# A change to a kernel

A Trainium2 kernel in raw Bass. Each change is traced through the code before it is run; then its result is given, and at the end why.

## The inputs

From the reference program:

~~~python
kernel_name = 'mk_seq_postln_d2_jaxref_r8_50f977'
~~~

The reference program's inputs, by name, type and shape:

~~~text
L0_attn_x: float32 [8, 512, 128]
L0_attn_Wq: float32 [128, 128]
L0_attn_Wm: float32 [128, 128]
L0_attn_W1: float32 [128, 256]
L0_attn_W2: float32 [256, 128]
L0_attn_g1: float32 [128]
L0_attn_b1: float32 [128]
L0_attn_g2: float32 [128]
L0_attn_b2: float32 [128]
L0_ffn_router_w: float32 [64, 128]
L0_ffn_w_gate: float32 [64, 128, 96]
L0_ffn_w_up: float32 [64, 128, 96]
L0_ffn_w_down: float32 [64, 96, 128]
L0_ffn_ws_gate_up: float32 [128, 192]
L0_ffn_ws_down: float32 [96, 128]
L1_attn_ln_w: float32 [128]
L1_attn_ln_b: float32 [128]
L1_attn_Wh: float32 [128, 512]
L1_attn_bh: float32 [512]
L1_attn_Wqk: float32 [128, 128]
L1_attn_bqk: float32 [128]
L1_attn_qk_w: float32 [4, 128]
L1_attn_qk_b: float32 [4, 128]
L1_attn_rel_table: float32 [32]
L1_attn_Wout: float32 [256, 128]
L1_attn_bout: float32 [128]
L1_ffn_Wg: float32 [8, 128]
L1_ffn_W1: float32 [8, 512, 128]
L1_ffn_b1: float32 [8, 512]
L1_ffn_Wo: float32 [128, 256]
L1_ffn_bo: float32 [128]
~~~

## The kernel

This version passes the check below. Parts that the changes do not touch are left out, as marked.

~~~python
import numpy as np
import concourse.bass as bass
from concourse import mybir
from contextlib import ExitStack
F32 = mybir.dt.float32
F32R = mybir.dt.float32r
I32 = mybir.dt.int32
U32 = mybir.dt.uint32
ALU = mybir.AluOpType
ACT = mybir.ActivationFunctionType
AX = mybir.AxisListType
P = 128
B, L, D = 8, 512, 128
# ... lines 14 to 19 left out
E0, K0N, F0, CAP = 64, 8, 96, 64
EP = E0 // 2
EP_EARLY = 12
EQ = E0 // 2
EPH = EP // 2
EARLY_OUT = 9
ROW = D + E0
NKEY = T * K0N
# ... lines 28 to 41 left out
def bcast_last(ap, n):
    shape = list(ap.shape) + [n]
    return ap.unsqueeze(len(shape) - 1).broadcast_to(shape)
# ... lines 45 to 65 left out
class StageA:
    N = B
    N_WEIGHTS = 10
    def __init__(self, sb, sem, where):
# ... lines 70 to 72 left out
        k("Wq", [P, D]); k("Wm", [P, D]); k("W1", [P, 2 * D]); k("W2", [P, 2, D]); k("rw", [E0, D]); k("rwT", [P, E0])
# ... lines 74 to 78 left out
        for u in range(2):
            k(f"x{u}", [P, NT * D]); k(f"r{u}", [P, NT * D]); k(f"xw{u}", [P, NT, ROW]); k(f"ex{u}", [P, NT * E0]); k(f"lg{u}", [P, NT * E0])
# ... lines 81 to 84 left out
        k("top", [P, NT, 8]); k("zap", [P, NT * E0]); k("mask", [P, 2, NT, 2, 4, EQ]); k("maskT", [P, 2, L], F32R); k("esum", [P, NT])
        self.s = {n: sem("a_" + n) for n in """weights consts setup_pe setup_act setup_dve
            xT_mm xT_sb q_mm negq eq q_sb feat_sb featT_mm featT_sb kv_mm kvs_sb num_mm z_step msg_sb msgT_mm msgT_sb
            hT_mm m2_mm hT_sb var_m gm_sb l_mm var_l gl_sb var_eps rstd r_step add st3 mv3 rstd3_step
            x1_sb x1T_mm x1T_kept lgt_mm lg_sb pick d_sb ex_sb mask_sb w_sb maskT_mm maskT_sb rank_mm key_sb""".split()}
        self.x_loaded = [sem(f"a_x_loaded{u}") for u in range(2)]
        self.xw_stored = [sem(f"a_xw_stored{u}") for u in range(2)]
# ... lines 92 to 98 left out
    def ahead(self, n):
        return 0 < n < self.N and n - 1 not in self.EVENTS
    def stored(self, eng):
        for u in range(2):
            eng.wait_ge(self.xw_stored[u], 32 * PAIRS)
# ... lines 104 to 164 left out
    def store(self, sp, n):
        u, at = n % 2, self.seq(n)
        xw = self.b[f"xw{u}"]
        sp.wait_ge(self.s["x1_sb"], n + 1)
        sp.wait_ge(self.s["w_sb"], n + 1)
        sp.dma_start(self.table_view[at], xw[:, :, :]).then_inc(self.xw_stored[u], 16)
        sp.dma_start(self.base_rows[:, at], xw[:, :, 0:D]).then_inc(self.xw_stored[u], 16)
    def pool(self, pool, between):
        g, b, s = self.nc.gpsimd, self.b, self.s
        for k in range(self.N + 3):
# ... lines 175 to 187 left out
            if 0 <= n < self.N:
                pool.wait_ge(s["var_m"], n + 1)
                pool.wait_ge(s["var_l"], n + 1)
# ... lines 191 to 205 left out
    def act(self, act):
        a, b, s, bank = self.nc.scalar, self.b, self.s, self.bank
        def setup_transposed():
# ... lines 209 to 211 left out
            a.copy(b["rwT"][:, :], bank[5][:, 0:E0]).then_inc(s["setup_act"], 1)
# ... lines 213 to 215 left out
        def square_sums(name, src, at):
            for j in range(NT):
                c = slice(j * D, (j + 1) * D)
# ... lines 219 to 225 left out
        def read_q(n):
            act.wait_ge(s["q_mm"], n + 1)
            if n:
                act.wait_ge(s["feat_sb"], n)
            a.activation(b["e"][:, :], bank[2][:, :], ACT.Relu, scale=-1.0).then_inc(s["negq"], 1)
            if n:
                act.wait_ge(s["kv_mm"], n)
            else:
                act.wait_ge(s["consts"], self.consts_q)
            a.copy(b["q"][:, :, 0:D], bank[2][:, :].rearrange("p (j d) -> p j d", d=D)).then_inc(s["q_sb"], 1)
        def exponential(n):
            act.wait_ge(s["negq"], n + 1)
            a.activation(b["e"][:, :], b["e"][:, :], ACT.Exp, scale=-1.0).then_inc(s["eq"], 1)
        copy_xT(0)
        read_q(0)
        exponential(0)
        for k in range(self.N + 3):
            if k == 0:
                setup_transposed()
            n = k - 1
            if 0 <= n < self.N:
                act.wait_ge(s["hT_mm"], 2 * n + 1)
                if n:
                    act.wait_ge(s["l_mm"], n)
                a.activation(b["hT"][:, 0, :], bank[5][:, :], ACT.Relu).then_inc(s["hT_sb"], 1)
                act.wait_ge(s["hT_mm"], 2 * n + 2)
                a.activation(b["hT"][:, 1, :], bank[6][:, :], ACT.Relu).then_inc(s["hT_sb"], 1)
            n = k
            if n < self.N:
                act.wait_ge(s["featT_mm"], n + 1)
                if n:
                    act.wait_ge(s["num_mm"], n)
                a.copy(b["featT"][:, :], bank[1][:, :]).then_inc(s["featT_sb"], 1)
                if n == 0:
                    setup_folded()
            n = k - 1
            if 0 <= n < self.N:
                act.wait_ge(s["m2_mm"], n + 1)
                if n:
                    act.wait_ge(s["var_eps"], n)
                square_sums("sq", bank[3], 0).then_inc(s["var_m"], 1)
            if self.ahead(k + 1):
                copy_xT(k + 1)
            n = k - 3
            if 0 <= n < self.N:
                act.wait_ge(s["d_sb"], n + 1)
                a.activation(b[f"ex{n % 2}"][:, :], b[f"ex{n % 2}"][:, :], ACT.Exp).then_inc(s["ex_sb"], 1)
            n = k - 1
            if 0 <= n < self.N:
                act.wait_ge(s["l_mm"], n + 1)
                act.wait_ge(s["var_m"], n + 1)
                square_sums("sq", bank[4], NT).then_inc(s["var_l"], 1)
            n = k - 2
            if 0 <= n < self.N:
                act.wait_ge(s["rstd3_step"], 4 * n + 4)
                if n >= 2:
                    act.wait_ge(self.xw_stored[n % 2], 32 * (n // 2))
                for j in range(NT):
                    ins = a.activation(b[f"xw{n % 2}"][:, j, 0:D], b[f"r{n % 2}"][:, j * D:(j + 1) * D], ACT.Identity,
                                       scale=b["rstd3"][:, j:j + 1], bias=b["nmu"][:, j:j + 1])
                ins.then_inc(s["x1_sb"], 1)
            for i in self.EVENTS.get(k, ()):
                act.wait_ge(s["maskT_mm"], i + 1)
                if i >= 2:
                    act.wait_ge(s["key_sb"], 2)
                a.copy(b["maskT"][:, i % 2, :], bank[0 if i == 3 else 1][:, :]).then_inc(s["maskT_sb"], 1)
            n = k - 2
            if 0 <= n < self.N:
                at = self.seq(n)
                act.wait_ge(s["x1T_mm"], n + 1)
                a.copy(self.x1T_all[:, at * L:(at + 1) * L], bank[0][:, :]).then_inc(s["x1T_kept"], 1)
            if k + 1 < self.N and not self.ahead(k + 1):
                copy_xT(k + 1)
            if self.ahead(k + 1):
                read_q(k + 1)
            n = k
            if n < self.N:
                act.wait_ge(s["msgT_mm"], n + 1)
                if n:
                    act.wait_ge(s["m2_mm"], n)
                a.copy(b["msgT"][:, :], bank[0][:, :]).then_inc(s["msgT_sb"], 1)
            if k + 1 < self.N:
                if not self.ahead(k + 1):
                    read_q(k + 1)
                exponential(k + 1)
            n = k - 2
            if 0 <= n < self.N:
                act.wait_ge(s["lgt_mm"], n + 1)
                if n >= 2:
                    act.wait_ge(s["mask_sb"], n - 1)
                a.copy(b[f"lg{n % 2}"][:, :], bank[5][:, 0:NT * E0]).then_inc(s["lg_sb"], 1)
    def dve(self, dve):
        v, b, s, bank, pair = self.nc.vector, self.b, self.s, self.bank, self.pair
        def setup():
            dve.wait_ge(s["weights"], 16 * self.N_WEIGHTS)
            v.tensor_reduce(b["wmu"][:, 0:1], b["Wm"][:, :], AX.X, ALU.add)
            v.tensor_reduce(b["wmu"][:, 1:3], b["W2"][:, :, :], AX.X, ALU.add).then_inc(s["setup_dve"], 1)
            dve.wait_ge(s["setup_dve"], 1)
            v.tensor_scalar(b["wmu"][:, 0:3], b["wmu"][:, 0:3], 1.0 / D, None, ALU.mult).then_inc(s["setup_dve"], 1)
            dve.wait_ge(s["setup_dve"], 2)
            v.tensor_scalar(b["Wmc"][:, :], b["Wm"][:, :], b["wmu"][:, 0:1], None, ALU.subtract)
            for name in ("g1", "g2"):
                v.tensor_scalar(b[name][:, :], b[name][:, :], 0.5, None, ALU.mult)
            for h in range(2):
                ins = v.tensor_scalar(b["W2c"][:, h, :], b["W2"][:, h, :], b["wmu"][:, 1 + h:2 + h], None, ALU.subtract)
            ins.then_inc(s["setup_dve"], 1)
        def by_half(ap):
# ... lines 333 to 339 stand in the diff
                dve.wait_ge(s["setup_dve"], 3)
            v.tensor_tensor(b["g" + name][:, :].rearrange("p (j d) -> p j d", d=D), src[:, :].rearrange("p (j d) -> p j d", d=D),
                            bcast_mid(g[:, :], NT), ALU.mult).then_inc(s[f"g{name}_sb"], 1)
        for k in range(self.N + 3):
            n = k
            if n < self.N:
                dve.wait_ge(s["eq"], n + 1)
                if n:
                    dve.wait_ge(s["kv_mm"], n)
                v.scalar_tensor_tensor(out=b["feat"][:, :], in0=bank[2][:, :], scalar=0.0, in1=b["e"][:, :], op0=ALU.max, op1=ALU.add).then_inc(s["feat_sb"], 1)
                if n == 0:
                    setup()
                    dve.wait_ge(s["consts"], self.consts_first)
            n = k - 2
            if 0 <= n < self.N:
                r = b[f"r{n % 2}"]
                dve.wait_ge(s["add"], 2 * n + 2)
                for j in range(NT):
                    ins = v.bn_stats(b["st3"][:, 6 * j:6 * j + 6], r[:, j * D:(j + 1) * D])
                ins.then_inc(s["st3"], 1)
            m = k - 3
            if 0 <= m < self.N:
                lg, ex = b[f"lg{m % 2}"][:, :].rearrange("p (j e) -> p j e", e=E0), b[f"ex{m % 2}"][:, :].rearrange("p (j e) -> p j e", e=E0)
                zap = b["zap"][:, :].rearrange("p (j e) -> p j e", e=E0)
            def aggregate():
                dve.wait_ge(s["st3"], n + 1)
                if n:
                    dve.wait_ge(s["rstd3_step"], 4 * n)
                for j in range(NT):
                    ins = v.bn_aggr(b["mv3"][:, 2 * j:2 * j + 2], b["st3"][:, 6 * j:6 * j + 6])
                ins.then_inc(s["mv3"], 1)
            def pick_top():
                dve.wait_ge(s["lg_sb"], m + 1)
                for j in range(NT):
                    ins = v.max(b["top"][:, j, :], lg[:, j, :])
                ins.then_inc(s["pick"], 1)
            def from_top():
                v.tensor_tensor(ex, lg, bcast_last(b["top"][:, :, 0], E0), ALU.subtract).then_inc(s["d_sb"], 1)
            def strike():
                for j in range(NT):
                    ins = v.match_replace(zap[:, j, :], b["top"][:, j, :], lg[:, j, :], NEG)
                ins.then_inc(s["pick"], 1)
            if k < self.N:
                if 0 <= m < self.N:
                    pick_top()
                if 0 <= n < self.N:
                    aggregate()
            else:
                if 0 <= n < self.N:
                    aggregate()
                if 0 <= m < self.N:
                    pick_top()
            if 0 <= m < self.N:
                dve.wait_ge(s["pick"], 5 * m + 1)
                if m < self.N - 1:
                    from_top()
                strike()
            n = k
            if n < self.N:
                dve.wait_ge(s["kv_mm"], n + 1)
                if n:
                    dve.wait_ge(s["num_mm"], n)
                v.tensor_tensor(b["kvs"][:, 0:D], bank[7][:, 0:D], b["headmask"][:, 0:D], ALU.mult)
                v.tensor_scalar(b["kvs"][:, D:D + H0], b["headmask"][:, D:D + H0], bank[7][:, D:D + 1], None, ALU.mult).then_inc(s["kvs_sb"], 1)
            if 0 <= m < self.N:
                dve.wait_ge(s["pick"], 5 * m + 2)
                mask = b["mask"][:, m // 4, :, :, m % 4, :]
                v.tensor_tensor(mask, by_half(zap), by_half(lg), ALU.not_equal).then_inc(s["mask_sb"], 1)
                if m == self.N - 1:
                    from_top()
            n = k - 1
            if 0 <= n < self.N:
                gain("m", n)
            if 0 <= m < self.N:
                dve.wait_ge(s["ex_sb"], m + 1)
                dve.wait_ge(s["mask_sb"], m + 1)
                v.tensor_tensor(by_half(ex), by_half(ex), mask, ALU.mult).then_inc(s["pick"], 1)
            if 0 <= n < self.N:
                gain("l", n)
            if 0 <= m < self.N:
                dve.wait_ge(s["pick"], 5 * m + 3)
                v.tensor_reduce(b["esum"][:, :], ex, AX.X, ALU.add).then_inc(s["pick"], 1)
                dve.wait_ge(s["pick"], 5 * m + 4)
                v.reciprocal(b["esum"][:, :], b["esum"][:, :]).then_inc(s["pick"], 1)
                dve.wait_ge(s["pick"], 5 * m + 5)
                if m >= 2:
                    dve.wait_ge(self.xw_stored[m % 2], 32 * (m // 2))
                v.tensor_tensor(b[f"xw{m % 2}"][:, :, D:ROW], ex, bcast_last(b["esum"][:, :], E0), ALU.mult).then_inc(s["w_sb"], 1)
            n = k
            if n < self.N:
                num = pair[3][:, :, 0:2 * (D + H0)].rearrange("p b (t c) -> p b t c", c=D + H0)
                msg = b["msg"][:, :].rearrange("p (b t c) -> p b t c", b=2, t=2)
                dve.wait_ge(s["num_mm"], n + 1)
                v.tensor_scalar(b["z"][:, :, :, :], num[:, :, :, D:D + H0], ATTN_EPS, None, ALU.add).then_inc(s["z_step"], 1)
                dve.wait_ge(s["z_step"], 2 * n + 1)
                v.reciprocal(b["z"][:, :, :, :], b["z"][:, :, :, :]).then_inc(s["z_step"], 1)
                dve.wait_ge(s["z_step"], 2 * n + 2)
                if n:
                    dve.wait_ge(s["msgT_mm"], n)
                for x in range(2):
                    ins = v.tensor_tensor(msg[:, x].rearrange("p t (h c) -> p t h c", c=DH), num[:, x, :, 0:D].rearrange("p t (h c) -> p t h c", c=DH),
                                          bcast_last(b["z"][:, x], DH), ALU.mult)
                ins.then_inc(s["msg_sb"], 1)
            n = k - 1
            def add_norms():
                r = b[f"r{n % 2}"]
                dve.wait_ge(s["rstd"], n + 1)
                dve.wait_ge(s["r_step"], n + 1)
                for name, at in (("m", 0), ("l", NT)):
                    dve.wait_ge(s[f"g{name}_sb"], n + 1)
                    if name == "l":
                        dve.wait_ge(s["add"], 2 * n + 1)
                    for j in range(NT):
                        c = slice(j * D, (j + 1) * D)
                        ins = v.scalar_tensor_tensor(out=r[:, c], in0=b["g" + name][:, c], scalar=b["rstd"][:, at + j:at + j + 1], in1=r[:, c], op0=ALU.mult, op1=ALU.add)
                    ins.then_inc(s["add"], 1)
            if k < self.N and k in self.EVENTS:
                self.write_keys(dve, self.EVENTS[k][0])
            if 0 <= n < self.N:
                add_norms()
            if k >= self.N and k in self.EVENTS:
                self.write_keys(dve, self.EVENTS[k][0])
    def write_keys(self, dve, i):
        v, b, s, bank = self.nc.vector, self.b, self.s, self.bank
        part, h = self.event(i)
        if i == 0:
            dve.wait_ge(s["consts"], self.consts_all)
        dve.wait_ge(s["rank_mm"], i + 1)
        at = h * 2 * L + part * L
        v.scalar_tensor_tensor(out=self.keyT[:, at:at + L], in0=bank[6 if i == 3 else 2][:, :], scalar=b["offs"][:, part:part + 1],
                               in1=b["maskT"][:, h, :].bitcast(F32), op0=ALU.add, op1=ALU.mult).then_inc(s["key_sb"], 1)
    def pe(self, pe):
        t, b, s, bank, pair, ident = self.nc.tensor, self.b, self.s, self.bank, self.pair, self.ident
        def transposes(dst, src):
            for j in range(NT):
                ins = t.transpose(dst[:, j * P:(j + 1) * P], src(j), ident[:, :])
            return ins
        def tile(name):
            return lambda j: b[name][:, j * D:(j + 1) * D]
        def x_transpose(n):
            self.wait_x(pe, n)
            transposes(bank[1], tile(f"x{n % 2}")).then_inc(s["xT_mm"], 1)
        def setup_transposes():
            pe.wait_ge(s["weights"], 16 * self.N_WEIGHTS)
            t.transpose(bank[4][:, 0:D], b["Wm"][:, :], ident[:, :]).then_inc(s["setup_pe"], 1)
            t.transpose(bank[5][:, 0:E0], b["rw"][:, :], ident[0:E0, 0:E0]).then_inc(s["setup_pe"], 1)
        def setup_fold():
            pe.wait_ge(s["setup_act"], 1)
            t.matmul(bank[4][:, 2 * D:4 * D], b["WmT"][:, :], b["W1"][:, :], start=True, stop=True).then_inc(s["setup_pe"], 1)
        def unread(count, dst):
            for _ in range(count):
                t.matmul(dst[:, 0:D], b["Wq"][:, :], b["Wq"][:, :], start=True, stop=True)
        pe.wait_ge(self.ident_ready, 1)
        x_transpose(0)
        def q_products(n):
            pe.wait_ge(s["xT_sb"], n + 1)
            if not self.ahead(n) and n:
                pe.wait_ge(s["key_sb"], 1)
            for j in range(NT):
                ins = t.matmul(bank[2][:, j * D:(j + 1) * D], b["xT"][:, j * P:(j + 1) * P], b["Wq"][:, :], start=True, stop=True)
            ins.then_inc(s["q_mm"], 1)
        q_products(0)
        setup_transposes()
        for k in range(self.N + 3):
            n = k - 1
            if 0 <= n < self.N:
                pe.wait_ge(s["msgT_sb"], n + 1)
                if n == 0:
                    pe.wait_ge(s["setup_act"], 3)
                    pe.wait_ge(s["setup_dve"], 3)
                if n >= 2:
                    pe.wait_ge(s["lg_sb"], n - 1)
                for h in range(2):
# ... lines 513 to 518 stand in the diff
            n = k
            if n < self.N:
                pe.wait_ge(s["feat_sb"], n + 1)
                transposes(bank[1], tile("feat")).then_inc(s["featT_mm"], 1)
                pe.wait_ge(s["q_sb"], n + 1)
                for j in range(NT):
                    ins = t.matmul(bank[7][:, 0:D + 1], b["feat"][:, j * D:(j + 1) * D], b["q"][:, j, 0:D + 1], start=(j == 0), stop=(j == NT - 1))
                ins.then_inc(s["kv_mm"], 1)
                if n == 0:
                    setup_fold()
                if self.ahead(k + 1):
                    pe.wait_ge(s["featT_sb"], n + 1)
                    x_transpose(k + 1)
            n = k - 1
            if 0 <= n < self.N:
# ... lines 534 to 539 stand in the diff
                ins.then_inc(s["l_mm"], 1)
            for i in self.EVENTS.get(k, ()):
                part, h = self.event(i)
                if i == 2:
                    unread(6, bank[1])
                pe.wait_ge(s["mask_sb"], 4 * part + 4)
                if k < self.N:
                    pe.wait_ge(s["featT_sb"], k + 1)
                transposes(bank[0 if i == 3 else 1], lambda j: b["mask"][:, part, j, h, :, :].rearrange("p u e -> p (u e)")).then_inc(s["maskT_mm"], 1)
            n = k
            if n < self.N:
                pe.wait_ge(s["featT_sb"], n + 1)
                pe.wait_ge(s["kvs_sb"], n + 1)
                for j in range(NT):
                    w = D + H0
                    ins = t.matmul(pair[3][:, j // 2, (j % 2) * w:(j % 2 + 1) * w], b["featT"][:, j * P:(j + 1) * P], b["kvs"][:, :], start=True, stop=True)
                ins.then_inc(s["num_mm"], 1)
                if self.ahead(k + 1):
# ... lines 558 to 565 stand in the diff
                pe.wait_ge(s["maskT_sb"], 1)
                x_transpose(k + 1)
            for i in self.EVENTS.get(k, ()):
                part, h = self.event(i)
                pe.wait_ge(s["maskT_sb"], i + 1)
                if i == 0:
                    pe.wait_ge(s["consts"], self.consts_all)
                if i == 1:
                    pe.wait_ge(s["key_sb"], 1)
                rank = bank[6 if i == 3 else 2]
                t.matmul(rank[:, :], b["one_r"][:, :], b["tok_r"][:, :], start=True, stop=False)
                if h:
                    t.matmul(rank[:, :], b["blk_r"][:, :], b["maskT"][:, 0, :], start=False, stop=False)
                t.matmul(rank[:, :], b["tri_r"][:, :], b["maskT"][:, h, :], start=False, stop=True).then_inc(s["rank_mm"], 1)
            n = k
# ... lines 581 to 586 stand in the diff
                    q_products(k + 1)
            n = k - 2
            if 0 <= n < self.N:
                at = self.seq(n)
                pe.wait_ge(s["x1T_kept"], n + 1)
                if k - 1 >= self.N:
                    pe.wait_ge(s["lg_sb"], n)
                if n == 0:
                    pe.wait_ge(s["setup_act"], 2)
                for j in range(NT):
                    ins = t.matmul(bank[5][:, j * E0:(j + 1) * E0], self.x1T_all[:, at * L + j * P:at * L + (j + 1) * P], b["rwT"][:, :], start=True, stop=True)
                ins.then_inc(s["lgt_mm"], 1)
class StageC:
    def __init__(self, nc, sb, sem):
        self.nc = nc
        keep = {}
        def k(name, shape, dt=F32):
            keep[name] = sb("c_" + name, shape, dt)
        k("rows", [NROWS, D]); k("cols", [P, NROWS]); k("whqk", [P, 2 * HID + QK])
        k("wh_hi", [P, 2 * HID + QK], F32R); k("wh_lo", [P, 2 * HID + QK], F32R)
        k("bias_row", [1, 2 * HID + QK]); k("last", [1, P]); k("shift", [P, P])
        k("quadw", [P, 2]); k("quadb", [P, 2])
        k("biasT", [P, P]); k("ltmask", [P, P]); k("rel", [1, 64]); k("ext", [1, 64])
        k("wout", [P, 2, D]); k("wo", [P, H1]); k("woT", [P, 2, D])
        k("bout_bc", [P, D]); k("bo_bc", [P, D]); k("wg8", [E1, D]); k("wg8c", [E1, D]); k("wgT", [P, E1])
        k("wg_hl", [P, 2 * E1], F32R)
        k("w1n", [P, 4 * E1, D]); k("w127", [P, 4 * E1])
        k("mhalf", [P, NT]); k("eps", [P, NT])
        self.k = keep
        self.sem = sem
        self.setup_loaded = sem("c_setup_loaded")
        self.setup_skew = sem("c_setup_skew")
        self.setup_pool = sem("c_setup_pool")
        self.act_setup = sem("c_setup_act")
        self.setup_cols = sem("c_setup_cols")
        self.w1_loaded = sem("c_w1_loaded")
        self.n_loads = 18
    def buffers(self, sb):
        b = {}
        def k(name, shape, dt=F32):
            b[name] = sb("c_" + name, shape, dt)
        k("c", [P, NT, K0N * D]); k("y", [P, NT * D])
        k("w1_hi", [P, E1, 2 * H1], F32R); k("w1_lo", [P, E1, 2 * H1], F32R)
        for u in range(2):
            k(f"x2{u}", [P, NT * D]); k(f"z{u}", [P, NT * D]); k(f"x3{u}", [P, NT * D])
            k(f"x3h{u}", [P, L], F32R); k(f"x3l{u}", [P, L], F32R)
            k(f"outb{u}", [P, NT * D]); k(f"sgt{u}", [P, L]); k(f"sg{u}", [P, 2, H1])
            k(f"acc{u}", [P, NT, H1]); k(f"comb{u}", [P, NT * E1]); k(f"csum{u}", [P, NT])
# ... lines 635 to 645 left out
        k("esum", [P, NT]); k("den", [P, NT])
# ... lines 647 to 737 left out
        t, k, bank = self.nc.tensor, self.k, self.bank
# ... lines 739 to 745 left out
    def setup_pe_fold(self, pe):
        t, k, bank = self.nc.tensor, self.k, self.bank
        pe.wait_ge(self.setup_pool, self.pool_shift)
        for dst, c in ((bank[7][:, 0:2 * HID], slice(0, 2 * HID)), (bank[3][:, 384:384 + QK], slice(2 * HID, 2 * HID + QK))):
# ... lines 750 to 753 left out
        a, k, bank = self.nc.scalar, self.k, self.bank
# ... lines 755 to 759 left out
        a, k, bank = self.nc.scalar, self.k, self.bank
# ... lines 761 to 806 left out
    def store_out(self, sp, f, u, half):
        dst = self.out_view[f] if isinstance(f, int) else self.out_view[bass.ds(f, 1)].rearrange("o p j d -> (o p) j d")
        src = self.b[f"outb{u}"][:, :].rearrange("p (j d) -> p j d", d=D)
        j = slice(2 * half, 2 * half + 2)
        sp.dma_start(dst[:, j, :], src[:, j, :]).then_inc(self.out_stored[u], 16)
    def pool(self, pool):
        g, b, s, k = self.nc.gpsimd, self.b, self.s, self.k
        def rstd(name, n, step, at, done, j=slice(0, NT), padded=False):
# ... lines 815 to 821 left out
        def rstd_f(t, half):
            n = 2 * t + (half + 1)
            rstd("f", n, "rf_step", n, "rs_f", slice(2 * half, 2 * half + 2), padded=last(t) and half == 1)
# ... lines 825 to 839 left out
        def body(pool, ur, ua, r=None, a=None, f=None, t=None):
# ... lines 841 to 868 left out
            if r is not None:
# ... lines 870 to 892 left out
                g.tensor_tensor(x2, y3d, bcast_last(mean, D), ALU.subtract).then_inc(s["rz_step"], 1)
                pool.wait_ge(s["rz_step"], at + 5)
                g.tensor_tensor(x2, x2, bcast_last(rs, D), ALU.mult).then_inc(s["rz_step"], 1)
# ... lines 896 to 904 left out
    def act(self, act):
        a_, b, s, k, bank = self.nc.scalar, self.b, self.s, self.k, self.bank
        cols, SIG = k["cols"], ACT.Sigmoid
        X, Y, Z = bank[5], bank[6], bank[7]
# ... lines 909 to 916 left out
        def make_z(r, ur):
            act.wait_ge(s["rz_step"], 9 * r + 2)
            for j in range(NT):
                c = slice(j * D, (j + 1) * D)
                ins = a_.activation(b[f"z{ur}"][:, c], b["y"][:, c], ACT.Identity, scale=b["rq"][:, j:j + 1], bias=b["nm"][:, j:j + 1])
            ins.then_inc(s["z"], 1)
        def first_pass(r, ur, ua):
            act.wait_ge(s["zT_mm"], 1)
            a_.copy(b["zh"][0:P - 1, :], X[0:P - 1, :]).then_inc(s["zh"], 1)
# ... lines 926 to 958 left out
        def body(act, ur, ua, r=None, a=None, f=None, t=None):
# ... lines 960 to 965 left out
            for q in range(2 * E1):
                if f is not None:
                    sig(f, q)
                if a is not None and q == AT["gate"]:
                    act.wait_ge(s["gate_mm"], 3 * a + 1)
                    gate(a, 0, X)
# ... lines 972 to 975 left out
                if a is not None:
                    if q == AT["zT"]:
                        act.wait_ge(s["zT_mm"], a + 1)
                        a_.copy(b["zh"][0:P - 1, :], X[0:P - 1, :]).then_inc(s["zh"], 1)
# ... lines 980 to 993 left out
                    if q == AT["gate2"]:
                        act.wait_ge(s["gate_mm"], 3 * a + 3)
                        gate(a, 2, X)
                    if q == AT["kT"]:
                        act.wait_ge(s["kT_mm"], a + 1)
                        a_.copy(b["kT"][:, :], X[:, 0:3 * P]).then_inc(s["kT"], 1)
# ... lines 1000 to 1016 left out
    def dve(self, dve):
        v, b, s, k, bank = self.nc.vector, self.b, self.s, self.k, self.bank
        cols = k["cols"]
        X, Y, Z = bank[5], bank[6], bank[7]
# ... lines 1021 to 1076 left out
        def states(a):
            kv1, kv2 = Z[:, HID:2 * HID], X[:, 0:HID]
# ... lines 1079 to 1102 left out
        def half_sum(t, ut, half):
            csum, T = b[f"csum{ut}"], bank[4]
            at = 5 * t + 3 * half
            if half == 0:
                v.tensor_reduce(csum[:, :], b[f"comb{ut}"][:, :].rearrange("p (j e) -> p j e", e=E1), AX.X, ALU.add).then_inc(s["bo4"], 1)
# ... lines 1108 to 1112 left out
            for j in tiles:
                c = slice(j * D, (j + 1) * D)
# ... lines 1115 to 1117 left out
            c = slice(2 * half * D, 2 * (half + 1) * D)
# ... lines 1119 to 1122 left out
            if last(t) and half == 1:
                pad_variance("f", 2 * t + 2, "rf_step", slice(2, 4))
# ... lines 1125 to 1128 left out
        def gating(a, ua, step):
# ... lines 1130 to 1134 left out
            if step == 1:
                dve.wait_ge(s["lg_mm"], a + 1)
                v.memset(self.landing(), 0.0)
                ins = v.tensor_reduce(t3(lg), Z[:, 256:256 + 2 * n].rearrange("p (j h e) -> p j e h", h=2, e=E1), AX.X, ALU.add)
# ... lines 1139 to 1144 left out
            elif step == 3:
                ins = v.tensor_tensor(t3(b["dif"][:, :]), t3(lg), bcast_last(top[:, :, 0], E1), ALU.subtract)
# ... lines 1147 to 1152 left out
            elif step == 6:
                v.tensor_tensor(mask, b["zap"][:, :], lg, ALU.not_equal)
                dve.wait_ge(s["sig_d"], a + 1)
                ins = v.reciprocal(inv, b["s2"][:, :])
            elif step == 7:
                ins = v.tensor_tensor(b["s1"][:, :], b["s1"][:, :], inv, ALU.mult)
            elif step == 8:
                v.tensor_reduce(zsum[:, 0:NT], s1, AX.X, ALU.add)
                ins = v.tensor_tensor(em, b["s1"][:, :], mask, ALU.mult)
            elif step == 9:
                ins = v.tensor_reduce(b["esum"][:, :], t3(em), AX.X, ALU.add)
            elif step == 10:
                ins = v.scalar_tensor_tensor(out=b["den"][:, :], in0=zsum[:, 0:NT], scalar=1e-9, in1=b["esum"][:, :], op0=ALU.mult, op1=ALU.add)
            elif step == 11:
                ins = v.reciprocal(b["den"][:, :], b["den"][:, :])
            elif step == 12:
                ins = v.tensor_tensor(t3(b[f"comb{ua}"][:, :]), t3(em), bcast_last(b["den"][:, :], E1), ALU.mult)
            ins.then_inc(s["gate_step"], 1)
        def first_pass(r, ua):
            dve.wait_ge(s["zh"], 1)
            v.tensor_tensor(b["zl"][0:P - 1, :], X[0:P - 1, :], b["zh"][0:P - 1, :].bitcast(F32), ALU.subtract).then_inc(s["zl"], 1)
# ... lines 1174 to 1179 left out
            v.tensor_tensor(t_, X[:, :].rearrange("p (j i) -> p j i", i=P), bcast_mid(k["biasT"][:, :], NT), ALU.add).then_inc(s["t1"], 1)
# ... lines 1181 to 1202 left out
            pad_variance("a", 1, "rs_step", slice(0, NT))
# ... lines 1204 to 1209 left out
        def body(dve, ur, ua, r=None, a=None, f=None, t=None):
# ... lines 1211 to 1214 left out
            for q in range(2 * E1):
# ... lines 1216 to 1219 left out
                if a is not None and q == AT["x3"]:
                    dve.wait_ge(s["rs_a"], a + 1)
                    norm("a", b[f"x3{ua}"], X, b["rs_a"], s["x3"])
# ... lines 1223 to 1228 left out
                if a is not None:
                    if q == AT["zT"]:
                        dve.wait_ge(s["zh"], a + 1)
                        v.tensor_tensor(b["zl"][0:P - 1, :], X[0:P - 1, :], b["zh"][0:P - 1, :].bitcast(F32), ALU.subtract).then_inc(s["zl"], 1)
                    if q == AT["gate"]:
                        prod(a, 0, X, b["gateT"][:, 0, :])
# ... lines 1235 to 1238 left out
                    if q == AT["gate2"]:
                        prod(a, 2, X, b["gateT"][:, 1, :])
                    if q == AT["sim"]:
                        dve.wait_ge(s["diag_mm"], 2 * a + 1)
                        t_, ml = b["t"][:, :, :], Y[:, :].rearrange("p (j i) -> p j i", i=P)
                        v.tensor_tensor(t_, X[:, :].rearrange("p (j i) -> p j i", i=P), bcast_mid(k["biasT"][:, :], NT), ALU.add).then_inc(s["t1"], 1)
# ... lines 1245 to 1256 left out
                    if q == AT["w"]:
                        dve.wait_ge(s["w_mm"], a + 1)
                        v.memset(self.landing(), 0.0)
                        stats("a", X, a + 1)
# ... lines 1261 to 1272 left out
    def pe(self, pe):
        t, b, s, k, bank = self.nc.tensor, self.b, self.s, self.k, self.bank
        X, Y, Z = bank[5], bank[6], bank[7]
# ... lines 1276 to 1293 left out
        def up(f, uf, q):
# ... lines 1295 to 1297 left out
            for x, freed in ((0, s["g0"]), (1, s["g"])):
# ... lines 1299 to 1301 left out
                tok = slice(j * P, (j + 1) * P)
                split3(self.pair[q % 2][:, x, :], b[f"x3h{uf}"][:, tok], b[f"x3l{uf}"][:, tok], b["w1_hi"][:, e, :], b["w1_lo"][:, e, :]).then_inc(s["u_mm"], 1)
        def half_transposes(n, un, half):
# ... lines 1305 to 1307 left out
            for x in range(2):
                for h in range(2):
                    c = slice((2 * x + h) * P, (2 * x + h + 1) * P)
                    ins = t.transpose(bank[4][:, c], b[f"acc{un}"][:, 2 * half + x, h * P:(h + 1) * P], ident[:, :])
            ins.then_inc(s["accT_mm"], 1)
        def half_output(n, un, half):
            pe.wait_ge(s["accT"], 2 * n + (half + 1))
            for x in range(2):
                j = 2 * half + x
                for h in range(2):
                    c = slice((2 * x + h) * P, (2 * x + h + 1) * P)
                    ins = t.matmul(bank[4][:, j * D:(j + 1) * D], b["accT"][:, c], k["woT"][:, h, :], start=(h == 0), stop=(h == 1))
            ins.then_inc(s["out_mm"], 1)
        def first_pass(ua):
            zh, zl, hi, lo = b["zh"], b["zl"], k["wh_hi"], k["wh_lo"]
            fill(40)
            for j in range(NT):
                pe.wait_ge(s["z"], j + 1)
                ins = t.transpose(X[:, j * P:(j + 1) * P], b[f"z{ua}"][:, j * D:(j + 1) * D], ident[:, :])
# ... lines 1327 to 1331 left out
            for j in (2, 3, 0, 1):
                dst = bank[2 + j // 2][:, (j % 2) * HID:(j % 2 + 1) * HID]
                tok = slice(j * P, (j + 1) * P)
# ... lines 1335 to 1341 left out
            for j in range(NT):
                tok = slice(j * P, (j + 1) * P)
                ins = t.matmul(X[:, tok], b["qk"][:, tok], b["qq"][:, tok], start=True, stop=True)
# ... lines 1345 to 1347 left out
            for j in range(NT):
                tok = slice(j * P, (j + 1) * P)
                ins = t.matmul(Y[:, tok], b["lk"][:, tok], b["lq"][:, tok], start=True, stop=True)
            ins.then_inc(s["diag_mm"], 1)
            for j in range(NT - 1):
                tok = slice(j * P, (j + 1) * P)
# ... lines 1354 to 1360 left out
            t.matmul(X[:, 0:HID], b["kT"][:, 2 * P:3 * P], b["v"][:, 2, :], start=True, stop=True).then_inc(s["kv_mm"], 1)
# ... lines 1362 to 1377 left out
        def attend(a, h, dst):
            c = slice(h * P, (h + 1) * P)
# ... lines 1380 to 1383 left out
            for j in range(1, NT):
                tok = slice(j * P, (j + 1) * P)
# ... lines 1386 to 1392 left out
        def logits(a, ua):
            pe.wait_ge(s["x3l"], a + 1)
            xh, xl = b[f"x3h{ua}"], b[f"x3l{ua}"]
            for j in range(NT):
                tok = slice(j * P, (j + 1) * P)
# ... lines 1398 to 1401 left out
        def body(pe, ur, ua, r=None, a=None, f=None, t=None):
# ... lines 1403 to 1409 left out
            for q in range(2 * E1):
                if f is not None:
                    up(f, uf, q)
                if a is not None and q == AT["zT"]:
                    pe.wait_ge(s["z"], a + NT)
                    for j in range(NT):
                        ins = t.transpose(X[:, j * P:(j + 1) * P], b[f"z{ua}"][:, j * D:(j + 1) * D], ident[:, :])
                    ins.then_inc(s["zT_mm"], 1)
                if a is not None and q == AT["gate"]:
                    pe.wait_ge(s["zl"], a + 1)
                    split3(X[:, :], hi[:, HID:HID + P], lo[:, HID:HID + P], zh[:, :], zl[:, :]).then_inc(s["gate_mm"], 1)
# ... lines 1421 to 1423 left out
                if t_ is not None and q == place("accT", 1, a):
                    if f is None:
                        fill(11, X)
# ... lines 1427 to 1429 left out
                if a is not None:
                    if q == AT["v"]:
                        pe.wait_ge(s["prod5"], 5 * a + 2)
                        for j in (2, 3, 0, 1):
                            dst = (Y, Z)[j // 2][:, (j % 2) * HID:(j % 2 + 1) * HID]
                            tok = slice(j * P, (j + 1) * P)
# ... lines 1436 to 1438 left out
                    if q == AT["gate2"]:
                        pe.wait_ge(s["prod5"], 5 * a + 1)
                        split3(X[:, :], hi[:, HID + P:2 * HID], lo[:, HID + P:2 * HID], zh[:, :], zl[:, :]).then_inc(s["gate_mm"], 1)
                    if q == AT["kT"]:
                        pe.wait_ge(s["quads"], a + 2)
                        pe.wait_ge(s["prod5"], 5 * a + 3)
                        for j in range(NT - 1):
                            tok = slice(j * P, (j + 1) * P)
                            ins = t.transpose(X[:, tok], b["lk"][:, tok], ident[:, :])
                        ins.then_inc(s["kT_mm"], 1)
                    if q == AT["sim"]:
                        pe.wait_ge(s["kT"], a + 1)
                        for j in range(NT):
                            tok = slice(j * P, (j + 1) * P)
                            ins = t.matmul(X[:, tok], b["qk"][:, tok], b["qq"][:, tok], start=True, stop=True)
                        ins.then_inc(s["diag_mm"], 1)
                        pe.wait_ge(s["prod5"], 5 * a + 5)
                        for j in range(NT):
                            tok = slice(j * P, (j + 1) * P)
# ... lines 1458 to 1461 left out
                    if q == AT["off"]:
                        pe.wait_ge(s["t1"], a + 1)
                        t.matmul(X[:, 0:HID], b["kT"][:, 2 * P:3 * P], b["v"][:, 2, :], start=True, stop=True).then_inc(s["kv_mm"], 1)
# ... lines 1465 to 1470 left out
                if a is not None:
                    if q == AT["w"]:
                        pe.wait_ge(s["x2"], a + 1)
                        t.matmul(X[:, :], ident[:, :], b[f"x2{ua}"][:, :], start=True, stop=False, skip_group_check=True)
                        pe.wait_ge(s["go"], 2 * a + 2)
                        mix(0, X, skip=True)
                        mix(1, X, skip=True).then_inc(s["w_mm"], 1)
# ... lines 1478 to 1488 left out
def build(nc, x_in, Wq, Wm, W1, W2, g1, b1, g2, b2, router_w, w_gate, w_up, w_down, ws_gate_up, ws_down,
          ln_w, ln_b, Wh, bh, Wqk, bqk, qk_w, qk_b, rel_table, Wout, bout, Wg, W1e, b1e, Wo, bo, out):
    ctx = ExitStack()
    with ctx:
# ... lines 1493 to 1498 left out
        table = nc.dram_tensor("token_rows", (T + 1, ROW), F32, kind="Internal").ap()
# ... lines 1500 to 1511 left out
        rows_all = sb("rows_all", [P, EP * ROW], where=AB)
        ZCOLS = 4096
# ... lines 1514 to 1516 left out
        both = sb("both", [EQ, 4 * CAP], where=AB)
# ... lines 1518 to 1537 left out
        bank = [pair[k // 2][:, k % 2, :] for k in range(8)]
# ... lines 1539 to 1544 left out
        NZ = NKEY * D // (P * ZCOLS)
# ... lines 1546 to 1560 left out
        def expert_weigh(dve, m):
            dve.wait_ge(s_["y_mm"], m + 1)
            for h in range(2):
                part = slice(h * CAP, (h + 1) * CAP)
                w = rows_all[part, m * ROW + D + 2 * m + h:m * ROW + D + 2 * m + h + 1]
# ... lines 1566 to 1587 left out
        C.bank, C.ident, C.landing, C.base_all = bank, ident, landing, base_all
        C.rows_scattered, C.y_sb, C.base_sb = s_["rows_scattered"], s_["y_sb"], s_["base_sb"]
        C.first_part = [(sem_, 16 + at) for sem_, at in ((SA.x_loaded[0], 16 * (B // 2 + 1)), (SA.x_loaded[1], 16 * (B // 2)),
                                                         (SA.xw_stored[0], 32 * PAIRS), (SA.xw_stored[1], 32 * PAIRS))]
# ... lines 1592 to 1596 left out
        SA.nc, SA.bank, SA.pair, SA.ident, SA.ident_ready = nc, bank, pair, ident, s_["ident_ready"]
# ... lines 1598 to 1603 left out
        def _(pool):
# ... lines 1605 to 1631 left out
            def gather(m):
                if m >= 8:
                    pool.wait_ge(gathered[m % 8], 16 * (m // 8))
                g.indirect_dma_start(rows_all[:, m * ROW:(m + 1) * ROW], None, table,
                                     bass.IndirectOffsetOnAxis(ap=tok_row[:, m:m + 1], axis=0)).then_inc(gathered[m % 8], 16)
            def scatter(m):
                pool.wait_ge(s_["y_sb"], m + 1)
                g.indirect_dma_start(contrib, bass.IndirectOffsetOnAxis(ap=dest_row[:, m:m + 1], axis=0),
                                     y_all[:, m * D:(m + 1) * D], None, bounds_check=NKEY - 1, oob_is_err=False).then_inc(s_["rows_scattered"], 16)
            pool.wait_ge(s_["zeros_written"], 16 * (NZ + 1))
            pool.wait_ge(s_["slot_index"], 2)
            for m in range(EPH):
                gather(m)
            C.setup_pool_late(pool)
            for m in range(EARLY_OUT):
                scatter(m)
            pool.wait_ge(s_["base_sb"], B)
            pool.wait_ge(s_["slot_index"], 4)
            for m in range(EPH, EP):
                gather(m)
                scatter(m - EPH + EARLY_OUT)
            for m in range(EPH + EARLY_OUT, EP):
                scatter(m)
            C.pool(pool)
        @block.sync
        def _(sp):
            SA.sync_weights(sp, dict(Wm=Wm, W1=W1, Wq=Wq, router_w=router_w, W2=W2, g1=g1, g2=g2, b1=b1, b2=b2,
                                     shared=[(wsgu_sb[:, :], ws_gate_up), (wsd_sb[:, :], ws_down)]))
            C.setup_sync(sp)
            sp.wait_ge(s_["zero_tile"], 1)
            sp.dma_start(table[T:T + 1, :], zeros[0:1, 0:ROW]).then_inc(s_["zeros_written"], 16)
            def zero(k):
                sp.dma_start(zero_view[k].rearrange("o p f -> (o p) f"), zeros).then_inc(s_["zeros_written"], 16)
            def early_gate_up():
                n = 2 * EP_EARLY
                sp.dma_start(wgu_e[:, :, 0, :], w_gate[0:n].rearrange("e p f -> p e f")).then_inc(s_["early_weights"], 16)
                sp.dma_start(wgu_e[:, :, 1, :], w_up[0:n].rearrange("e p f -> p e f")).then_inc(s_["early_weights"], 16)
            def early_down():
                sp.dma_start(wd_e[:, :, :], w_down[0:2 * EP_EARLY].rearrange("e p f -> p e f")).then_inc(s_["early_weights"], 16)
                sp.dma_start(C.k["w1n"][:, :, :], W1e.rearrange("e (c p) d -> p (e c) d", p=P)).then_inc(C.w1_loaded, 16)
            for n in range(B + 3):
                if n + 2 < B:
                    SA.load(sp, n + 2)
                if n == 0:
                    early_gate_up()
                if n == 1:
                    early_down()
                if n == 2:
                    C.setup_sync_skew(sp)
                if n >= 3:
                    SA.store(sp, n - 3)
                if 1 <= n <= NZ:
                    zero(slice(n - 1, n))
            SA.stored(sp)
            sp.wait_ge(SA.s["key_sb"], PAIRS)
            KL = EP - EP_EARLY
            for k in range(0, 2 * KL, KL // 2):
                e0 = 2 * EP_EARLY + k
                n = KL // 2
                sp.dma_start(wgu_l[:, k:k + n, 0, :], w_gate[e0:e0 + n].rearrange("e p f -> p e f")).then_inc(s_["late_weights"], 16)
                sp.dma_start(wgu_l[:, k:k + n, 1, :], w_up[e0:e0 + n].rearrange("e p f -> p e f")).then_inc(s_["late_weights"], 16)
                sp.dma_start(wd_l[:, k:k + n, :], w_down[e0:e0 + n].rearrange("e p f -> p e f")).then_inc(s_["late_weights"], 16)
            C.sync(sp)
        @block.scalar
        def _(act):
            a = nc.scalar
            SA.act(act)
            C.setup_act(act)
            act.wait_ge(s_["zeros_written"], 16 * (NZ + 1))
            def shared_up(n):
                u = n % 2
                act.wait_ge(s_["sg_mm"], n + 1)
                a.activation(sgs[u], bank[4 * u][0:F0, :], ACT.Silu)
                a.copy(sus[u], bank[4 * u + 1][0:F0, :]).then_inc(s_["su_sb"], 1)
            def shared_down(n):
                u = n % 2
                act.wait_ge(s_["ysh_mm"], n + 1)
                a.copy(yss[u], bank[4 * u + 2][:, :]).then_inc(s_["ysh_sb"], 1)
            shared_up(0)
            C.setup_act_fold(act)
            for n in range(B):
                if n + 1 < B:
                    shared_up(n + 1)
                C.setup_act_w1(act, n)
                shared_down(n)
            for m in range(EP):
                act.wait_ge(s_["xgT_mm"], m + 1)
                a.copy(xgT[m % 2][:, :], bank[m % 2][:, 0:P]).then_inc(s_["xgT_sb"], 1)
                if m >= 1:
                    expert_silu(act, m - 1)
            expert_silu(act, EP - 1)
            C.act(act)
        @block.vector
        def _(dve):
            v = nc.vector
            SA.dve(dve)
            rounds = [0]
            def step(ins):
                rounds[0] += 1
                ins.then_inc(s_["round_done"], 1)
                dve.wait_ge(s_["round_done"], rounds[0])
            def top_round(h, r):
                keys, best = keyT[:, h * 2 * L:(h + 1) * 2 * L], cand[:, 8 * r:8 * r + 8]
# ... lines 1735 to 1748 left out
            def rows(h):
                part = slice(h * EPH, (h + 1) * EPH)
# ... lines 1751 to 1794 left out
        def _(pe):
# ... lines 1796 to 1826 left out
            for m in range(EP + 2):
                if m == EP_EARLY:
                    pe.wait_ge(s_["late_weights"], 16 * 12)
                if m < EP:
                    pe.wait_ge(gathered[m % 8], 16 * (m // 8 + 1))
                    t.transpose(bank[m % 2][:, 0:P], rows_all[:, m * ROW:m * ROW + D], ident[:, :]).then_inc(s_["xgT_mm"], 1)
# ... lines 1833 to 1857 left out
~~~

## The check

Each version is built for the chip and then run in the instruction-level simulator with its race detector on. The run must end, and the outputs must be finite and agree with the reference within bounds. A version can fail by a data race, a semaphore race, a deadlock, NaN or inf, wrong values, a read of memory that it has not written, or a refusal by the build. The simulator fills memory that was never written with NaN and refuses most reads of bytes that still belong to an earlier tile. The race detector takes semaphore waits and drains, with what follows from them, as order. Queue order serves between TensorE's matmuls and transposes, except in the row-tile case below; on another engine it does not order a compute instruction's write after an earlier compute instruction's read, whatever the distance. It also counts as data races, when nothing orders them, two engines on one PSUM bank and 32-partition quadrant, reads included; two matmuls from different row tiles of one tiling mode into one bank and quadrant; and two Pool instructions in which different Q7 cores both read or both write the same 16 partitions, the cores being counted from each operand's start partition. A wait on an engine's compute instruction covers its earlier compute instructions. Most reads of SBUF or PSUM bytes last written under another tensor's name are refused, padding included.

## Change 1, to the kernel above

~~~diff
--- before.py
+++ after.py
@@ -333,7 +333,7 @@
             return ap.rearrange("p j (h e) -> p j h e", h=2)
         def gain(name, n):
             src, g = (bank[3], b["g1"]) if name == "m" else (bank[4], b["g2"])
-            dve.wait_ge(s["var_" + name], n + 1)
+            dve.wait_ge(s["m2_mm" if name == "m" else "l_mm"], n + 1)
             if n:
                 dve.wait_ge(s["add"], 2 * n)
             else:
@@ -513,6 +513,7 @@
                     t.matmul(bank[5 + h][:, :], b["WmW1"][:, h * D:(h + 1) * D], b["msgT"][:, :], start=True, stop=True).then_inc(s["hT_mm"], 1)
                 if n:
                     pe.wait_ge(s["gm_sb"], n)
+                    pe.wait_ge(s["var_m"], n)
                 for j in range(NT):
                     ins = t.matmul(bank[3][:, j * D:(j + 1) * D], b["msgT"][:, j * P:(j + 1) * P], b["Wmc"][:, :], start=True, stop=True)
                 ins.then_inc(s["m2_mm"], 1)
@@ -534,6 +535,7 @@
                 pe.wait_ge(s["hT_sb"], 2 * n + 2)
                 if n:
                     pe.wait_ge(s["gl_sb"], n)
+                    pe.wait_ge(s["var_l"], n)
                 for j in range(NT):
                     for h in range(2):
                         ins = t.matmul(bank[4][:, j * D:(j + 1) * D], b["hT"][:, h, j * P:(j + 1) * P], b["W2c"][:, h, :], start=(h == 0), stop=(h == 1))
@@ -558,8 +560,7 @@
                     q_products(k + 1)
             n = k - 2
             if 0 <= n < self.N:
-                if n == self.N - 1:
-                    unread(20, bank[0])
+                unread(20 if n == self.N - 1 else 4, bank[0])
                 pe.wait_ge(s["x1_sb"], n + 1)
                 transposes(bank[0], lambda j: b[f"xw{n % 2}"][:, j, 0:D]).then_inc(s["x1T_mm"], 1)
             if k + 1 < self.N and not self.ahead(k + 1):
@@ -581,6 +582,8 @@
             if n < self.N:
                 if n >= 2:
                     pe.wait_ge(s["x1T_kept"], n - 1)
+                if n:
+                    unread(4, bank[0])
                 pe.wait_ge(s["msg_sb"], n + 1)
                 transposes(bank[0], tile("msg")).then_inc(s["msgT_mm"], 1)
                 if k + 1 < self.N and not self.ahead(k + 1):
~~~

### Trace

1. The diff, hunk by hunk.
 - `gain` (DVE): the wait on `var_m`/`var_l` becomes a wait on `m2_mm`/`l_mm`. It reads bank[3] or bank[4] and writes `gm`/`gl`.
 - PE before the m2 matmuls into bank[3]: adds `wait_ge(s["var_m"], n)` for n ≥ 1.
 - PE before the l matmuls into bank[4]: adds `wait_ge(s["var_l"], n)` for n ≥ 1.
 - PE before the x1 transposes: `unread` now runs for every n, 4 matmuls into bank[0][:, 0:128], or 20 at n = 7.
 - PE before the msg transposes: `unread(4, bank[0])` for n ≥ 1.

2. The two added PE waits, deadlock first. At PE k = 2, n = 1 it needs `var_m` ≥ 1. ACT signals that in its k = 1 trip, after `m2_mm` ≥ 1, issued by PE at k = 1. PE at k = 2 already waited `msgT_sb` ≥ 2, which ACT signals late in trip k = 1, behind both `square_sums` calls. So `var_m` ≥ 1 and `var_l` ≥ 1 are already met. At the last trip, k = 8, n = 7, `var_m` ≥ 7 comes from ACT trip k = 7, before `msgT_sb` = 8. No cycle is added.

3. The first `unread`, into bank[0]. Could it overwrite data ACT still reads? At k = 2, bank[0] last held msgT(1). PE waited `msgT_sb` ≥ n + 1 = 2 at the top of k = 2, so that copy is done. At k = 5 the wait is `msgT_sb` ≥ 5, covering msgT(4). At k = 9, n = 7, the previous holder is x1T(6); the PE tail of k = 8 waited `x1T_kept` ≥ 7. Mask event 3 uses bank[0] but needs `mask_sb` ≥ 8, which DVE gives at k = 10, where n = 8 falls outside the block. This one holds.

4. The second `unread`. At k = 1 bank[0] held msgT(0), covered by `msgT_sb` ≥ 1. At k = 2 it held x1T(0), and `if n >= 2: pe.wait_ge(s["x1T_kept"], n - 1)` gives ≥ 1 just before the call. At k = 7 the value is 6, covering x1T(5). The operands are `Wq` twice, loaded before `q_products(0)` reads it; the 128-column output fits a bank. The later transposes overwrite bank[0] in PE order.

5. The `gain` wait. What is ACT doing on bank[3] then? ACT at k = 1, n = 0: `act.wait_ge(s["m2_mm"], n + 1)`, then `square_sums("sq", bank[3], 0).then_inc(s["var_m"], 1)`. The body is partly left out, but the source passed is bank[3], looped over NT slices. DVE at k = 1, n = 0 now waits `m2_mm` ≥ 1 and `setup_dve` ≥ 3, then multiplies from bank[3]. Both are released by the same increment.

6. Does some other DVE wait before `gain("m", 0)` imply `var_m` ≥ 1? DVE at k = 1 waits `eq` ≥ 2 (ACT `exponential(1)`, end of trip k = 0, before the sums), `kv_mm` ≥ 1 and ≥ 2, and `num_mm` ≥ 1. `kv_mm` = 2 comes from PE k = 1 after `feat_sb` ≥ 2 and `q_sb` ≥ 2; `q_sb` = 2 is ACT `read_q(1)`, also in trip k = 0. PE's earlier waits at k = 1 are `msgT_sb` ≥ 1 and `setup_act` ≥ 3, and neither follows the sums of trip k = 1. `setup_dve` is DVE's own. Nothing orders DVE after ACT's read.

7. Is ACT perhaps ordered after DVE's gain? ACT's trip k = 1 up to the sums waits `hT_mm` 1 and 2, `featT_mm` ≥ 2, `num_mm` ≥ 1, `m2_mm` ≥ 1. `featT_mm` = 2 depends on `feat_sb` = 2, a DVE instruction earlier than the gain. `gm_sb` is not among them. No order exists in that direction.

8. Are two reads harmless? The Trainium skill's PSUM page says ScalarE-read with VectorE-read on one bank and 32-partition quadrant raises PSUM_COLLISION and mostly returns wrong data. The check also counts it as a race. Both operands cover all 128 partitions of the bank.

9. A middle trip, k = 4, n = 3: DVE adds `add` ≥ 6, the norms of the previous tile, and ACT waits `var_eps` ≥ 3. Both concern n − 1, so the bank[3] reads of n = 3 stay unordered. For bank[4], both sides start from `l_mm`; DVE's intervening `ex_sb` wait precedes `square_sums` on bank[4] in ACT's trip, so it does not order them. The PE waits only guard the next overwrite.

10. Weighing: the PE additions close and no hang appears. ACT `square_sums` and DVE `gain` on bank[3] are unordered already at n = 0, on every schedule as far as waits go. The forecast is a PSUM bank conflict reported as a data race.

Verdict before the run: it fails with a data race (chance of passing: 3 in 100).

### Result

The version failed with a data race.

~~~text
PsumBankConflict: PSUM bank conflict (core 0): DVE READ(pair1) and the earlier Activation READ(pair1) both use PSUM bank 3, partitions 0-31, and nothing orders them: the earlier instruction is Activation instruction #20 and engine DVE is only synchronized with Activation instructions through #13.
Prior Instruction I-1409 : ACT Activation out=[dt.float32@a_sq_set+384:[[512, 128], [1, 128]], dt.float32@a_var_set+3:[[8, 128], [1, 1]]] in=[dt.float32@pair1_set+896:[[1024, 128], [1, 128]], 0, 0.08838834764831843, 0] func=ActivationFunctionType.Square  update:S[a_var_m]++1
Current Instruction I-3135 : DVE TensorTensor wait:S[a_setup_dve]>=3 out=[dt.float32@a_gm_set:[[512, 128], [1, 512]]] in=[dt.float32@pair1_set+512:[[1024, 128], [1, 512]], dt.float32@a_g1_set:[[128, 128], [0, 4], [1, 128]]] op=AluOpType.mult  update:S[a_gm_sb]++1
~~~

## Trying a fix

Steps 5 to 8 found it: `gain`'s new wait on `m2_mm` leaves DVE I-3135 synchronized through Activation #13 while #20 (I-1409) reads bank 3. Bank 4 has the same gap through `l_mm`. `square_sums` must follow `gm_sb` and `gl_sb`; this keeps the early gain.

~~~diff
--- before.py
+++ after.py
@@ -264,4 +264,5 @@
                 if n:
                     act.wait_ge(s["var_eps"], n)
+                act.wait_ge(s["gm_sb"], n + 1)
                 square_sums("sq", bank[3], 0).then_inc(s["var_m"], 1)
             if self.ahead(k + 1):
@@ -275,4 +276,5 @@
                 act.wait_ge(s["l_mm"], n + 1)
                 act.wait_ge(s["var_m"], n + 1)
+                act.wait_ge(s["gl_sb"], n + 1)
                 square_sums("sq", bank[4], NT).then_inc(s["var_l"], 1)
             n = k - 2
~~~

Each ACT read now follows the DVE read of its bank, and the added PE waits on `var_m` and `var_l` guard the next overwrite. The risk is a cycle: before `gain("m", n)` DVE needs only ACT work of the previous trip, and before `gain("l", n)` also `ex_sb`, which ACT signals ahead of its bank[4] sums. `add_norms` still waits for `rstd`. Left-out Pool lines or a lost indirect order remain a small risk. Chance of passing: 87 in 100.

The patched version passed the check.

The run confirms the patch; the two added waits were not tested apart, and the patched version was not run on a chip. It cures the fault by reversing the old order, and gives up the overlap of gain and squares on one bank. That `square_sums` "must follow" the gains is true only of keeping the early gain: either order of the two reads would remove the conflict. The forecast says that DVE needs "also `ex_sb`" before the bank[4] gain; `l_mm` also needs `hT_sb` of that trip, likewise ahead of the sums. Left-out Pool lines stay unread.

## Why change 1 failed

The rule is in the check and in the Trainium skill's PSUM page: two engines on one PSUM bank and 32-partition quadrant need an order, even when both only read.

Before the change, `dve.wait_ge(s["var_" + name], n + 1)` put each gain after the squares of its tile. The matmul's own increment frees both readers and orders neither against the other.

A chip is exposed too. The skill says overlapping ScalarE and VectorE reads raise `PSUM_COLLISION` and mostly return wrong data. Actual overlap in this kernel was not run.

The trace in hindsight. Steps 5 to 8 decided it, and they hold. Step 9 named a second pair on bank[4]; no run shows it, but the code supports it, since `ex_sb` precedes the bank[4] squares. With the patched version's order, `gm_sb` and `gl_sb` come before the squares, so the PE waits on `var_m` and `var_l` name ACT's later read before the next overwrite. Step 3's `mask_sb` ≥ 8 for event 3 rests on the left-out `event`. The failing result did not test the `unread` calls in bank[0]; the patched version keeps them and passes.

To carry over. When a wait on another reader's completion is replaced by a wait on the producer, check whether the two readers share a PSUM bank and quadrant. Read against read on two engines still needs an order there.
